# A change to a kernel

A Trainium2 kernel in Tile for eight cores. Each change is traced through the code before it is run; then its result is given, and at the end why.

## The inputs

From the reference program:

~~~python
kernel_name = 'mk_pixart_resid_d1_seqx_r8_0818f0'
~~~

The reference program's inputs, by name, type and shape, before any split over the cores:

~~~text
x: bfloat16 [2, 512, 128]
cond_1024: bfloat16 [2, 128]
ctx_1024: bfloat16 [2, 32, 128]
L0_xcond_attn1_wq: bfloat16 [128, 1024]
L0_xcond_attn1_wk: bfloat16 [128, 1024]
L0_xcond_attn1_wv: bfloat16 [128, 1024]
L0_xcond_attn1_wo: bfloat16 [1024, 128]
L0_xcond_attn1_bo: bfloat16 [128]
L0_xcond_attn2_wq: bfloat16 [128, 1024]
L0_xcond_attn2_wk: bfloat16 [128, 1024]
L0_xcond_attn2_wv: bfloat16 [128, 1024]
L0_xcond_attn2_wo: bfloat16 [1024, 128]
L0_xcond_attn2_bo: bfloat16 [128]
L0_xcond_ff_w1: bfloat16 [128, 1024]
L0_xcond_ff_b1: bfloat16 [1024]
L0_xcond_ff_w2: bfloat16 [512, 128]
L0_xcond_ff_b2: bfloat16 [128]
L0_xcond_norm1_w: bfloat16 [128, 256]
L0_xcond_norm1_b: bfloat16 [256]
L0_xcond_norm2_w: bfloat16 [128, 256]
L0_xcond_norm2_b: bfloat16 [256]
L0_xcond_norm3_w: bfloat16 [128, 256]
L0_xcond_norm3_b: bfloat16 [256]
L0_ffn_router_w: bfloat16 [8, 128]
L0_ffn_router_b: bfloat16 [8]
L0_ffn_w1: bfloat16 [8, 128, 512]
L0_ffn_b1: bfloat16 [8, 512]
L0_ffn_w2: bfloat16 [8, 512, 128]
L0_ffn_b2: bfloat16 [8, 128]
L0_ffn_gamma: bfloat16 [128]
L0_ffn_beta: bfloat16 [128]
~~~

## The kernel

This version passes the check below. Lines that stand in the diff are not repeated here, as marked.

~~~python
import concourse.bass as bass
import concourse.tile as tile
from concourse import mybir
from concourse.masks import make_identity
F32 = mybir.dt.float32
# ... lines 6 to 13 stand in the diff
        "cond_1024": ("core_a", None),
        "ctx_1024": ("core_a", None, None),
    }
def kernel(tc, ins, outs):
# ... lines 18 to 27 stand in the diff
        nc.allow_low_precision(reason="bf16 operands"),
    ):
        def sb(shape, dt, name):
            return wp.tile(shape, dt, name=name)
        def mm1(shape, dt, name):
# ... lines 33 to 336 stand in the diff
            cc.wait_inc(recv, 16, acquire=[every[:]])
        nc.sync.dma_start(out=out.rearrange("b (p j) d -> p b j d", j=4), in_=every[:].rearrange("p (b j) d -> p b j d", j=4))
~~~

## The check

Each version is built for the chip and then run in the instruction-level simulator with its race detector on. The run must end, and the outputs must be finite and agree with the reference within bounds. A version can fail by a data race, a semaphore race, a deadlock, NaN or inf, wrong values, a read of memory that it has not written, or a refusal by the build. The simulator fills memory that was never written with NaN and refuses most reads of bytes that still belong to an earlier tile. Tile gives a tile its slot at its first write; tiles of one tag take their slots in the order in which the code first writes them, while other ready work may be reordered; a deadlock over slots is found when the kernel is built. The race detector takes semaphore waits and drains, with what follows from them, as order. Queue order serves between TensorE's matmuls and transposes, except in the row-tile case below; on another engine it does not order a compute instruction's write after an earlier compute instruction's read, whatever the distance. It also counts as data races, when nothing orders them, two engines on one PSUM bank and 32-partition quadrant, reads included; two matmuls from different row tiles of one tiling mode into one bank and quadrant; and two Pool instructions in which different Q7 cores both read or both write the same 16 partitions, the cores being counted from each operand's start partition. A wait on an engine's compute instruction covers its earlier compute instructions. Most reads of SBUF or PSUM bytes last written under another tensor's name are refused, padding included.

## Change 1, to the kernel above

~~~diff
--- before.py
+++ after.py
@@ -6,8 +6,8 @@
 BF = mybir.dt.bfloat16
 ACT = mybir.ActivationFunctionType
 OP = mybir.AluOpType
-AX = mybir.AxisListType
 EPS = 1e-5
+P = "L0_xcond_"
 def input_shard_spec():
     return {
         "x": ("core_a", None, None),
@@ -18,10 +18,9 @@
     nc = tc.nc
     PE, V, S, G = nc.tensor, nc.vector, nc.scalar, nc.gpsimd
     out = outs[0]
-    P = "L0_xcond_"
     with (
         tc.sbuf_pool(name="w", bufs=1) as wp,
-        tc.sbuf_pool(name="rot", bufs=2) as rp,
+        tc.sbuf_pool(name="rot", bufs=3) as rp,
         tc.psum_pool(name="psc", bufs=2) as psc,
         tc.psum_pool(name="pmm", bufs=3) as pmm,
         tc.psum_pool(name="pr", bufs=1) as pr,
@@ -33,304 +32,456 @@
             return pmm.tile(shape, dt, name=name, tag="mm")
         def mm2(shape, dt, name):
             return psc.tile(shape, dt, name=name, tag="sc")
-        def mm(o, l, r, start=True, stop=True, skip=False):
-            return PE.matmul(o, l, r, start=start, stop=stop, skip_group_check=skip)
-        pid = nc.sync.partition_id()
-        S.preload_act_table_set("natural_log_exp_and_others")
-        xk = sb([128, 4, 128], BF, "xk")
-        xo = sb([128, 128], BF, "xo")
-        xsrc = ins["x"][0].rearrange("(p j) d -> p j d", j=4)
-        nc.scalar.dma_start(out=xk[:], in_=xsrc)
-        def load_w(name, shape, eng, tname):
-            t = sb(shape, BF, tname)
-            src = ins[name]
-            eng.dma_start(out=t[:], in_=src[:, :])
-            return t
-        rows = sb([1, 5120], BF, "rows")
-        rowoff = {}
-        off = 0
-        def load_row(key, ap, n, eng):
-            nonlocal off
-            rowoff[key] = (off, n)
-            eng.dma_start(out=rows[0:1, off:off + n], in_=ap)
-            off += n
-        def row(key, a=0, n=None):
-            o, m = rowoff[key]
-            n = m - a if n is None else n
-            return rows[0:1, o + a:o + a + n]
-        load_row("cond", ins["cond_1024"][0:1, :], 128, nc.sync)
-        nw = sb([128, 3, 256], BF, "nw")
-        nc.sync.dma_start(out=nw[:, 0, :], in_=ins[P + "norm1_w"][:, :])
-        load_row("nb1", ins[P + "norm1_b"][None, :], 256, nc.sync)
-        jv = pid % 4
-        nc.sync.dma_start(out=xo[:, None, :], in_=xsrc[:, bass.ds(jv, 1), :])
-        wk1 = load_w(P + "attn1_wk", [128, 1024], nc.scalar, "wk1")
-        wq1 = load_w(P + "attn1_wq", [128, 1024], nc.sync, "wq1")
-        wv1 = load_w(P + "attn1_wv", [128, 1024], nc.scalar, "wv1")
-        wq2 = load_w(P + "attn2_wq", [128, 1024], nc.sync, "wq2")
-        ctx = sb([32, 128], BF, "ctx")
-        nc.sync.dma_start(out=ctx[:], in_=ins["ctx_1024"][0])
-        wk2 = load_w(P + "attn2_wk", [128, 1024], nc.sync, "wk2")
-        wv2 = load_w(P + "attn2_wv", [128, 1024], nc.sync, "wv2")
-        def load_c(name, ap, c, tname):
-            t = sb([128, c, 128], BF, tname)
-            nc.sync.dma_start(out=t[:], in_=ap.rearrange("(c p) d -> p c d", p=128))
-            return t
-        wo1 = load_c("wo1", ins[P + "attn1_wo"][:, :], 8, "wo1")
-        wo2 = load_c("wo2", ins[P + "attn2_wo"][:, :], 8, "wo2")
-        nc.sync.dma_start(out=nw[:, 1, :], in_=ins[P + "norm2_w"][:, :])
-        nc.sync.dma_start(out=nw[:, 2, :], in_=ins[P + "norm3_w"][:, :])
-        load_row("nb2", ins[P + "norm2_b"][None, :], 256, nc.sync)
-        load_row("nb3", ins[P + "norm3_b"][None, :], 256, nc.sync)
-        load_row("bo1", ins[P + "attn1_bo"][None, :], 128, nc.sync)
-        load_row("bo2", ins[P + "attn2_bo"][None, :], 128, nc.sync)
-        w1 = load_w(P + "ff_w1", [128, 1024], nc.sync, "w1")
-        w2 = load_c("w2", ins[P + "ff_w2"][:, :], 4, "w2")
-        load_row("fb1", ins[P + "ff_b1"][None, :], 1024, nc.sync)
-        load_row("fb2", ins[P + "ff_b2"][None, :], 128, nc.sync)
-        ew1 = sb([128, 512], BF, "ew1")
-        nc.sync.dma_start(out=ew1[:], in_=ins["L0_ffn_w1"][0])
-        ew2 = load_c("ew2", ins["L0_ffn_w2"][0], 4, "ew2")
-        load_row("eb1", ins["L0_ffn_b1"][0:1, :], 512, nc.sync)
-        load_row("eb2", ins["L0_ffn_b2"][0:1, :], 128, nc.sync)
-        load_row("gam", ins["L0_ffn_gamma"][None, :], 128, nc.sync)
-        load_row("bet", ins["L0_ffn_beta"][None, :], 128, nc.sync)
-        ident = sb([128, 128], BF, "ident")
-        make_identity(nc, ident[:])
-        ones = sb([1, 512], BF, "ones")
-        V.memset(ones[:], 1.0)
-        vext = sb([128, 4, 16, 65], BF, "vext")
-        G.memset(vext[:, :, :, 64:65], 1.0)
-        qbd = sb([128, 8, 256], BF, "qbd")
-        G.memset(qbd[:], 0.0)
-        k2bd = sb([128, 8, 64], BF, "k2bd")
-        G.memset(k2bd[:], 0.0)
-        v2bd = sb([128, 8, 128], BF, "v2bd")
-        G.memset(v2bd[:], 0.0)
-        hsel = sb([128, 4], BF, "hsel")
-        G.memset(hsel[:], 0.0)
-        for i in range(4):
-            G.memset(hsel[32 * i:32 * i + 32, i:i + 1], 1.0)
-        pc = mm1([128, 8], F32, "pc")
-        mm(pc[:, 0:1], row("cond"), ones[0:1, 0:1])
-        condT = sb([128, 1], BF, "condT")
-        S.copy(condT[:], pc[:, 0:1])
-        emb = sb([128, 6], F32, "emb")
-        def adaln_cols(i):
-            pe = mm1([128, 8], F32, "pe%d" % i)
+        def mm(o, l, r, start=True, stop=True, skip=False, tr=None):
+            return PE.matmul(o, l, r, start=start, stop=stop, skip_group_check=skip, is_transpose=tr)
+        every = sb([128, 8, 128], BF, "every")
+        mine = sb([128, 128], BF, "mine")
+        with tc.manual_schedule():
+            pid = V.partition_id()
+            jv = V.snap(pid % 4)
+            S.preload_act_table_set("natural_log_exp_and_others")
+            xk = sb([128, 4, 128], BF, "xk")
+            nc.sync.dma_start(out=xk[:], in_=ins["x"][0].rearrange("(p j) d -> p j d", j=4))
+            rows = sb([1, 4096], BF, "rows")
+            rowoff = {}
+            pos = [0]
+            def load_row(key, ap, n, eng):
+                rowoff[key] = pos[0]
+                eng.dma_start(out=rows[0:1, pos[0]:pos[0] + n], in_=ap)
+                pos[0] += n
+            def row(key, a=0, n=128):
+                o = rowoff[key] + a
+                return rows[0:1, o:o + n]
+            wk1 = sb([128, 1024], BF, "wk1")
+            wq1 = sb([128, 1024], BF, "wq1")
+            wv1 = sb([128, 1024], BF, "wv1")
+            nw = sb([128, 3, 256], BF, "nw")
+            H = (slice(0, 512), slice(512, 1024))
+            load_row("cond", ins["cond_1024"][0:1, :], 128, nc.sync)
+            nc.sync.dma_start(out=nw[:, 0, :], in_=ins[P + "norm1_w"][:, :])
+            nc.sync.dma_start(out=wk1[:, H[0]], in_=ins[P + "attn1_wk"][:, H[0]])
+            nc.sync.dma_start(out=wq1[:, H[0]], in_=ins[P + "attn1_wq"][:, H[0]])
+            nc.sync.dma_start(out=wv1[:, H[0]], in_=ins[P + "attn1_wv"][:, H[0]])
+            nc.sync.dma_start(out=wk1[:, H[1]], in_=ins[P + "attn1_wk"][:, H[1]])
+            nc.sync.dma_start(out=wq1[:, H[1]], in_=ins[P + "attn1_wq"][:, H[1]])
+            nc.sync.dma_start(out=wv1[:, H[1]], in_=ins[P + "attn1_wv"][:, H[1]])
+            ctx = sb([32, 128], BF, "ctx")
+            nc.sync.dma_start(out=ctx[:], in_=ins["ctx_1024"][0])
+            def load_w(name, n, tname):
+                t = sb([128, n], BF, tname)
+                nc.sync.dma_start(out=t[:], in_=name)
+                return t
+            def load_c(ap, c, tname):
+                t = sb([128, c, 128], BF, tname)
+                nc.sync.dma_start(out=t[:], in_=ap.rearrange("(c p) d -> p c d", p=128))
+                return t
+            wk2 = load_w(ins[P + "attn2_wk"][:, :], 1024, "wk2")
+            wq2 = load_w(ins[P + "attn2_wq"][:, :], 1024, "wq2")
+            wv2 = load_w(ins[P + "attn2_wv"][:, :], 1024, "wv2")
+            wo1 = load_c(ins[P + "attn1_wo"][:, :], 8, "wo1")
+            nc.sync.dma_start(out=nw[:, 1, :], in_=ins[P + "norm2_w"][:, :])
+            nc.sync.dma_start(out=nw[:, 2, :], in_=ins[P + "norm3_w"][:, :])
+            wo2 = load_c(ins[P + "attn2_wo"][:, :], 8, "wo2")
+            w1 = load_w(ins[P + "ff_w1"][:, :], 1024, "w1")
+            w2 = load_c(ins[P + "ff_w2"][:, :], 4, "w2")
+            ew1 = load_w(ins["L0_ffn_w1"][0], 512, "ew1")
+            ew2 = load_c(ins["L0_ffn_w2"][0], 4, "ew2")
+            z = sb([128, 128], BF, "z")
+            V.memset(z[:], 0.0)
+            ones = sb([1, 128], BF, "ones")
+            V.memset(ones[:], 1.0)
+            eps2 = sb([128, 2], F32, "eps2")
+            V.memset(eps2[:, 0:1], EPS * EPS)
+            V.memset(eps2[:, 1:2], EPS)
+            load_row("nb1", ins[P + "norm1_b"][None, :], 256, nc.gpsimd)
+            ident = sb([128, 128], BF, "ident")
+            make_identity(nc, ident[:])
+            vext = sb([128, 4, 16, 65], BF, "vext")
+            G.memset(vext[:, :, :, 64:65], 1.0)
+            load_row("bo1", ins[P + "attn1_bo"][None, :], 128, nc.gpsimd)
+            load_row("nb2", ins[P + "norm2_b"][None, :], 256, nc.gpsimd)
+            load_row("nb3", ins[P + "norm3_b"][None, :], 256, nc.gpsimd)
+            load_row("bo2", ins[P + "attn2_bo"][None, :], 128, nc.gpsimd)
+            load_row("fb1", ins[P + "ff_b1"][None, :], 1024, nc.gpsimd)
+            load_row("fb2", ins[P + "ff_b2"][None, :], 128, nc.gpsimd)
+            load_row("eb1", ins["L0_ffn_b1"][0:1, :], 512, nc.gpsimd)
+            load_row("eb2", ins["L0_ffn_b2"][0:1, :], 128, nc.gpsimd)
+            gam = sb([128, 128], BF, "gam")
+            G.dma_start(out=gam[:], in_=ins["L0_ffn_gamma"][None, :].to_broadcast([128, 128]))
+            bet = sb([128, 128], BF, "bet")
+            G.dma_start(out=bet[:], in_=ins["L0_ffn_beta"][None, :].to_broadcast([128, 128]))
+            k2bd = sb([128, 8, 64], BF, "k2bd")
+            G.memset(k2bd[:], 0.0)
+            v2bd = sb([128, 8, 128], BF, "v2bd")
+            G.memset(v2bd[:], 0.0)
+            hsel = sb([128, 4], BF, "hsel")
+            G.memset(hsel[:], 0.0)
+            for i in range(4):
+                G.memset(hsel[32 * i:32 * i + 32, i:i + 1], 1.0)
+            def warm(t, n, cols=4):
+                for _ in range(n):
+                    mm(t[:, 0:cols, :], z[:], z[:, None, :].to_broadcast([128, cols, 128]))
+            dm = mm2([128, 8, 128], F32, "dm0")
+            warm(dm, 5)
+            emb = sb([128, 6], F32, "emb")
+            condT = sb([128, 1], BF, "condT")
+            pc = mm1([128, 8], F32, "pc")
+            mm(pc[:, 0:1], row("cond"), ones[0:1, 0:1])
+            S.copy(condT[:], pc[:, 0:1])
+            def adaln_mm(i):
+                pe = mm1([128, 2], F32, "pe%d" % i)
+                for k in range(2):
+                    mm(pe[:, k:k + 1], nw[:, i, k * 128:(k + 1) * 128], condT[:], start=(k == 0), stop=False)
+                for k in range(2):
+                    mm(pe[:, k:k + 1], row("nb%d" % (i + 1), k * 128), ones[0:1, 0:1], start=False, stop=(k == 1))
+                return pe
+            def adaln_ev(i, pe):
+                V.tensor_scalar(emb[:, 2 * i:2 * i + 1], pe[:, 0:1], 1.0, None, OP.add)
+                V.tensor_copy(emb[:, 2 * i + 1:2 * i + 2], pe[:, 1:2])
+            def sc_(i):
+                return emb[:, 2 * i:2 * i + 1]
+            def sh_(i):
+                return emb[:, 2 * i + 1:2 * i + 2]
+            def lncol(var, n, mul, add):
+                l = rp.tile([128, 4], F32, name="lnv", tag="lnv")
+                S.activation(l[:, 0:n], var, ACT.Ln, bias=add, scale=mul)
+                return l
+            def rstd(dst, l, n):
+                S.activation(dst, l[:, 0:n], ACT.Exp, scale=-0.5)
+            st = sb([128, 5, 6], F32, "st")
+            mv = sb([128, 5, 2], F32, "mv")
+            xown = xk[:, bass.ds(jv, 1), :]
+            V.bn_stats(st[:, 4, :], xown)
+            V.bn_stats(st[:, 0, :], xk[:, 0, :])
+            V.bn_aggr(mv[:, 4, :], st[:, 4, :])
+            ro = sb([128, 2], F32, "ro")
+            rk = sb([128, 4], F32, "rk")
+            l = lncol(mv[:, 4, 1:2], 1, 1.0 + EPS, eps2[:, 0:1])
+            rstd(ro[:, 0:1], l, 1)
+            for t in range(1, 4):
+                V.bn_stats(st[:, t, :], xk[:, t, :])
+            for t in range(4):
+                V.bn_aggr(mv[:, t, :], st[:, t, :])
+            l = lncol(mv[:, 0:4, 1], 4, 1.0 + EPS, eps2[:, 0:1])
+            rstd(rk[:], l, 4)
+            nk = sb([128, 5, 128], BF, "nk")
+            V.tensor_scalar(nk[:, 4:5, :], xown, mv[:, 4, 0:1], ro[:, 0:1], OP.subtract, OP.mult)
+            pe = adaln_mm(0)
+            adaln_ev(0, pe)
+            wkT = sb([128, 8, 128], BF, "wkT")
+            qT = sb([128, 8, 128], BF, "qT")
+            qp = sb([128, 2, 2, 4, 128], BF, "qp")
+            hTo = sb([128, 128], BF, "hTo")
+            hT = sb([128, 4, 128], BF, "hT")
+            def wk_T(a):
+                pw = mm1([128, 4, 128], BF, "pwk%d" % a)
+                for c in range(4):
+                    PE.transpose(pw[:, c, :], wk1[:, (4 * a + c) * 128:(4 * a + c + 1) * 128], ident[:])
+                return pw
+            pw = wk_T(0)
+            S.copy(wkT[:, 0:4, :], pw[:])
+            warm(dm, 1)
+            po = mm1([128, 128], BF, "po")
+            PE.transpose(po[:], nk[:, 4, :], ident[:])
+            V.tensor_scalar(hTo[:], po[:], sc_(0), sh_(0), OP.mult, OP.add)
+            for t in range(4):
+                V.tensor_scalar(nk[:, t, :], xk[:, t, :], mv[:, t, 0:1], rk[:, t:t + 1], OP.subtract, OP.mult)
+            def q_mm(a):
+                pq = mm2([128, 4, 128], F32, "pq%d" % a)
+                for c in range(4):
+                    mm(pq[:, c, :], wq1[:, (4 * a + c) * 128:(4 * a + c + 1) * 128], hTo[:], start=(c == 0), stop=(c == 3))
+                return pq
+            def qp_mm(a):
+                pp = mm2([128, 2, 4, 128], F32, "pqp%d" % a)
+                for c in range(4):
+                    for g in range(2):
+                        sl = slice(64 * g, 64 * g + 64)
+                        mm(pp[:, g, c, :], wkT[sl, 4 * a + c, :], qT[sl, 4 * a + c, :], start=(c == 0), stop=(c == 3))
+                return pp
+            pq = q_mm(0)
+            S.copy(qT[:, 0:2, :], pq[:, 0:2, :])
+            S.copy(qT[:, 2:4, :], pq[:, 2:4, :])
+            pt = mm1([128, 4, 128], BF, "ptk")
+            for t in range(4):
+                PE.transpose(pt[:, t, :], nk[:, t, :], ident[:])
+            V.tensor_scalar(hT[:], pt[:], sc_(0), sh_(0), OP.mult, OP.add)
+            pp = qp_mm(0)
+            S.copy(qp[:, 0, 0], pp[:, 0])
+            V.tensor_copy(qp[:, 0, 1], pp[:, 1])
+            pw = wk_T(1)
+            def v_mm(a, t):
+                pv = mm1([128, 8, 64], F32, "pv")
+                mm(pv[:], hT[:, t, :], wv1[:, H[a]])
+                return pv
+            def v_ev(a, t, pv, eng=None):
+                dst = vext[:, t, 8 * a:8 * a + 8, 0:64]
+                if eng is S:
+                    S.copy(dst, pv[:])
+                else:
+                    V.tensor_copy(dst, pv[:])
+            att = sb([128, 16, 64], BF, "att")
+            attT = sb([128, 8, 128], BF, "attT")
+            sums = sb([128, 32], F32, "sums")
+            rec = sb([128, 32], F32, "rec")
+            def scores(a, g, t):
+                ps = mm2([128, 2, 4, 128], F32, "ps")
+                for i in ((0, 1) if g is None else (g,)):
+                    mm(ps[:, i], hT[:, t, :], qp[:, a, i])
+                return ps
+            def exps(ps, g):
+                e = rp.tile([128, 2, 4, 128], BF, name="e", tag="e")
+                if g is None:
+                    S.activation(e[:], ps[:], ACT.Exp, scale=0.125)
+                else:
+                    S.activation(e[:, g], ps[:, g], ACT.Exp, scale=0.125)
+                return e
+            def av(O, e, a, g, t):
+                for i in ((0, 1) if g is None else (g,)):
+                    for c in range(4):
+                        mm(O[i][:, c, :], e[:, i, c, :], vext[:, t, 8 * a + 2 * c + i, :],
+                           start=(t == 0 and c == 0), stop=(t == 3 and c == 3))
+            def normalize(O, a, g):
+                k = 8 * a + 4 * g
+                V.reciprocal(rec[:, k:k + 4], O[:, :, 64])
+                V.tensor_tensor(att[:].rearrange("p (a c g) d -> p a g c d", a=2, g=2)[:, a, g], O[:, :, 0:64],
+                                rec[:, k:k + 4, None].to_broadcast([128, 4, 64]), OP.mult)
+                V.tensor_copy(sums[:, k:k + 4], O[:, :, 64])
+            R = pr.tile([128, 128], F32, name="R")
+            def project(a, eng):
+                pa = mm1([128, 4, 128], BF, "pa%d" % a)
+                for c in range(4):
+                    h = 8 * a + 2 * c
+                    PE.transpose(pa[:, c, :], att[:, h:h + 2, :].rearrange("p a b -> p (a b)"), ident[:])
+                if eng is S:
+                    S.copy(attT[:, 4 * a:4 * a + 4, :], pa[:])
+                else:
+                    V.tensor_copy(attT[:, 4 * a:4 * a + 4, :], pa[:])
+                for c in range(4):
+                    mm(R[:], attT[:, 4 * a + c, :], wo1[:, 4 * a + c, :], start=False, stop=(a == 1 and c == 3))
+            ps0 = scores(0, None, 0)
+            e0 = exps(ps0, None)
+            pv = v_mm(0, 0)
+            v_ev(0, 0, pv)
+            ps1 = scores(0, None, 1)
+            V.tensor_copy(wkT[:, 4:8, :], pw[:])
+            pv = v_mm(0, 1)
+            v_ev(0, 1, pv)
+            e1 = exps(ps1, None)
+            pq = q_mm(1)
+            V.tensor_copy(qT[:, 4:8, :], pq[:])
+            O = [mm1([128, 4, 65], F32, "O%d" % g) for g in range(2)]
+            av(O, e0, 0, None, 0)
+            ps2 = scores(0, None, 2)
+            pv = v_mm(0, 2)
+            v_ev(0, 2, pv)
+            e2_ = exps(ps2, None)
+            pp = qp_mm(1)
+            V.tensor_copy(qp[:, 1, 0], pp[:, 0])
+            V.tensor_copy(qp[:, 1, 1], pp[:, 1])
+            av(O, e1, 0, None, 1)
+            ps3 = scores(0, None, 3)
+            pv = v_mm(0, 3)
+            v_ev(0, 3, pv)
+            e3 = exps(ps3, None)
+            av(O, e2_, 0, None, 2)
+            seq = [(g, t) for g in range(2) for t in range(4)]
+            pss = {0: scores(1, 0, 0)}
+            es = {0: exps(pss[0], 0)}
+            pv = v_mm(1, 0)
+            v_ev(1, 0, pv)
+            av(O, e3, 0, None, 3)
+            x0 = sb([128, 128], BF, "x0")
+            l = lncol(mv[:, 4, 1:2], 1, 1.0, eps2[:, 1:2])
+            rstd(ro[:, 1:2], l, 1)
+            pss[1] = scores(1, 0, 1)
+            es[1] = exps(pss[1], 0)
+            pv = v_mm(1, 1)
+            v_ev(1, 1, pv)
+            normalize(O[0], 0, 0)
+            pss[2] = scores(1, 0, 2)
+            es[2] = exps(pss[2], 0)
+            normalize(O[1], 0, 1)
+            pv = v_mm(1, 2)
+            v_ev(1, 2, pv)
+            O1 = [mm1([128, 4, 65], F32, "Ob0"), None]
+            av(O1, es[0], 1, 0, 0)
+            pss[3] = scores(1, 0, 3)
+            es[3] = exps(pss[3], 0)
+            V.tensor_scalar(x0[:, None, :], xown, mv[:, 4, 0:1], ro[:, 1:2], OP.subtract, OP.mult)
+            xo = sb([128, 128], BF, "xo")
+            V.tensor_copy(xo[:, None, :], xown)
+            pv = v_mm(1, 3)
+            v_ev(1, 3, pv)
+            av(O1, es[1], 1, 0, 1)
+            pss[4] = scores(1, 1, 0)
+            es[4] = exps(pss[4], 1)
+            mm(R[:], ident[:], x0[:], start=True, stop=False)
+            mm(R[:], ones[:], row("bo1"), start=False, stop=False)
+            av(O1, es[2], 1, 0, 2)
+            pss[5] = scores(1, 1, 1)
+            es[5] = exps(pss[5], 1)
+            project(0, V)
+            av(O1, es[3], 1, 0, 3)
+            normalize(O1[0], 1, 0)
+            O1[1] = mm1([128, 4, 65], F32, "Ob1")
+            av(O1, es[4], 1, 1, 0)
+            pss[6] = scores(1, 1, 2)
+            es[6] = exps(pss[6], 1)
+            av(O1, es[5], 1, 1, 1)
+            pcx = mm1([128, 32], BF, "pcx")
+            PE.transpose(pcx[:], ctx[:], ident[0:32, 0:32])
+            ctxT = sb([128, 32], BF, "ctxT")
+            V.tensor_copy(ctxT[:], pcx[:])
+            pss[7] = scores(1, 1, 3)
+            es[7] = exps(pss[7], 1)
+            pk2 = mm1([128, 2, 8, 32], F32, "pk2")
+            for c in range(8):
+                mm(pk2[:, 0, c, :], wk2[:, c * 128:(c + 1) * 128], ctxT[:], start=(c == 0), stop=False)
+            for c in range(8):
+                mm(pk2[:, 1, c, :], wv2[:, c * 128:(c + 1) * 128], ctxT[:], start=False, stop=(c == 7))
+            kv2 = sb([128, 2, 8, 32], BF, "kv2")
+            V.tensor_copy(kv2[:], pk2[:])
+            for g in range(2):
+                sl = slice(64 * g, 64 * g + 64)
+                G.tensor_copy(k2bd[sl, :, 32 * g:32 * g + 32], kv2[sl, 0])
+            v2v = v2bd[:].rearrange("p (c e) m -> p c e m", e=2)
+            kv2v = kv2[:, 1].rearrange("p (c e) m -> p c e m", e=2)
+            for g in range(2):
+                sl = slice(64 * g, 64 * g + 64)
+                for e in range(2):
+                    o = 64 * e + 32 * g
+                    G.tensor_copy(v2v[sl, :, e, o:o + 32], kv2v[sl, :, e, :])
+            pw2 = mm1([128, 8, 128], BF, "pwq2")
+            for c in range(8):
+                PE.transpose(pw2[:, c, :], wq2[:, c * 128:(c + 1) * 128], ident[:])
+            wq2T = sb([128, 8, 128], BF, "wq2T")
+            V.tensor_copy(wq2T[:], pw2[:])
+            av(O1, es[6], 1, 1, 2)
+            av(O1, es[7], 1, 1, 3)
+            normalize(O1[1], 1, 1)
+            dm = mm2([128, 8, 128], F32, "dm1")
+            pA = mm1([128, 512], F32, "pA")
+            for c in range(8):
+                mm(pA[:, 64 * c:64 * c + 64], wq2T[:, c, :], k2bd[:, c, :], start=(c == 0), stop=(c == 7))
+            project(1, S)
+            A = sb([128, 4, 128], BF, "A")
+            V.tensor_copy(A[:].rearrange("p a b -> p (a b)"), pA[:])
+            pe1_ = adaln_mm(1)
+            pe2_ = adaln_mm(2)
+            pB = mm1([128, 4, 128], F32, "pB")
+            for c in range(8):
+                mm(pB[:, c // 2, :], v2bd[:, c, :], wo2[:, c, :], start=(c == 0), stop=(c == 7))
+            Bv = sb([128, 4, 128], BF, "Bv")
+            class LN:
+                def __init__(self, src, name):
+                    self.src, self.name = src, name
+                    s6 = rp.tile([128, 6], F32, name="s6" + name, tag="s6")
+                    V.bn_stats(s6[:], src)
+                    self.m2 = rp.tile([128, 2], F32, name="m2" + name, tag="m2")
+                    V.bn_aggr(self.m2[:], s6[:])
+                    l = lncol(self.m2[:, 1:2], 1, 1.0, eps2[:, 1:2])
+                    self.r = rp.tile([128, 1], F32, name="r" + name, tag="r")
+                    rstd(self.r[:], l, 1)
+                    self.xc = sb([128, 128], BF, "xc" + name)
+                    V.tensor_scalar(self.xc[:], src, self.m2[:, 0:1], None, OP.subtract)
+                def norm(self):
+                    self.n = sb([128, 128], BF, "n" + self.name)
+                    V.tensor_scalar(self.n[:], self.xc[:], self.r[:], None, OP.mult)
+                def tr(self, i=None):
+                    p = mm1([128, 128], BF, "pn" + self.name)
+                    PE.transpose(p[:], self.n[:], ident[:])
+                    self.t = sb([128, 128], BF, "nT" + self.name)
+                    if i is None:
+                        V.tensor_copy(self.t[:], p[:])
+                    else:
+                        V.tensor_scalar(self.t[:], p[:], sc_(i), sh_(i), OP.mult, OP.add)
+            ln2 = LN(R[:], "2")
+            adaln_ev(1, pe1_)
+            ln2.norm()
+            ln2.tr(1)
+            warm(dm, 2)
+            V.tensor_copy(Bv[:], pB[:])
+            adaln_ev(2, pe2_)
+            pz = mm1([128, 4, 128], F32, "pz")
+            for c in range(4):
+                mm(pz[:, c, :], A[:, c, :], ln2.t[:], start=(c == 0), stop=(c == 3))
+            mm(R[:], ones[:], row("bo2"), start=False, stop=False, skip=True)
+            pgg = [mm2([128, 4, 128], F32, "pgate"), None]
+            e2 = sb([128, 4, 128], BF, "e2")
+            S.activation(e2[:], pz[:], ACT.Exp, scale=0.125)
+            warm(dm, 2)
+            psm = mm1([128, 16], F32, "psm")
+            for c in range(4):
+                mm(psm[:, 4 * c:4 * c + 4], e2[:, c, :], hsel[:], start=(c == 0), stop=(c == 3))
+            r2 = sb([128, 16], BF, "r2")
+            V.reciprocal(r2[:], psm[:])
+            V.tensor_copy(sums[:, 16:32], psm[:])
+            prb = mm1([128, 4, 128], BF, "prb")
+            for c in range(4):
+                mm(prb[:, c, :], r2[:, 4 * c:4 * c + 4, None].to_broadcast([128, 4, 32]), ident[:], tr=True)
+            a2 = sb([128, 4, 128], BF, "a2")
             for k in range(2):
-                mm(pe[:, k:k + 1], nw[:, i, k * 128:(k + 1) * 128], condT[:], start=(k == 0), stop=False)
-                mm(pe[:, k:k + 1], row("nb%d" % (i + 1), k * 128, 128), ones[0:1, 0:1], start=False, stop=(k == 1))
-            V.tensor_scalar(emb[:, 2 * i:2 * i + 1], pe[:, 0:1], 1.0, None, OP.add)
-            V.tensor_copy(emb[:, 2 * i + 1:2 * i + 2], pe[:, 1:2])
-        def sc_(i):
-            return emb[:, 2 * i:2 * i + 1]
-        def sh_(i):
-            return emb[:, 2 * i + 1:2 * i + 2]
-        adaln_cols(0)
-        def rsqrt_cols(dst, var, n, mul, add):
-            l = rp.tile([128, 8], F32, name="lnv", tag="lnv")
-            S.activation(l[:, 0:n], var, ACT.Ln, bias=add, scale=mul)
-            S.activation(dst, l[:, 0:n], ACT.Exp, scale=-0.5)
-        st = sb([128, 5, 6], F32, "st")
-        mv = sb([128, 5, 2], F32, "mv")
-        for t in range(4):
-            V.bn_stats(st[:, t, :], xk[:, t, :])
-            V.bn_aggr(mv[:, t, :], st[:, t, :])
-        rk = sb([128, 4], F32, "rk")
-        eps2 = sb([128, 2], F32, "eps2")
-        V.memset(eps2[:, 0:1], EPS * EPS)
-        V.memset(eps2[:, 1:2], EPS)
-        rsqrt_cols(rk[:], mv[:, 0:4, 1], 4, 1.0 + EPS, eps2[:, 0:1])
-        V.bn_stats(st[:, 4, :], xo[:])
-        V.bn_aggr(mv[:, 4, :], st[:, 4, :])
-        ro = sb([128, 2], F32, "ro")
-        rsqrt_cols(ro[:, 0:1], mv[:, 4, 1:2], 1, 1.0 + EPS, eps2[:, 0:1])
-        rsqrt_cols(ro[:, 1:2], mv[:, 4, 1:2], 1, 1.0, eps2[:, 1:2])
-        nk = sb([128, 5, 128], BF, "nk")
-        for t in range(4):
-            V.tensor_scalar(nk[:, t, :], xk[:, t, :], mv[:, t, 0:1], rk[:, t:t + 1], OP.subtract, OP.mult)
-        V.tensor_scalar(nk[:, 4, :], xo[:], mv[:, 4, 0:1], ro[:, 0:1], OP.subtract, OP.mult)
-        x0 = sb([128, 128], BF, "x0")
-        V.tensor_scalar(x0[:], xo[:], mv[:, 4, 0:1], ro[:, 1:2], OP.subtract, OP.mult)
-        hT = sb([128, 5, 128], BF, "hT")
-        pt = mm1([128, 5, 128], BF, "ptk")
-        for t in range(5):
-            PE.transpose(pt[:, t, :], nk[:, t, :], ident[:])
-        V.tensor_scalar(hT[:], pt[:], sc_(0), sh_(0), OP.mult, OP.add)
-        wkT = sb([128, 8, 128], BF, "wkT")
-        pw = mm1([128, 8, 128], BF, "pwk")
-        for c in range(8):
-            PE.transpose(pw[:, c, :], wk1[:, c * 128:(c + 1) * 128], ident[:])
-        S.copy(wkT[:], pw[:])
-        pq = mm2([128, 8, 128], F32, "pq")
-        for c in range(8):
-            mm(pq[:, c, :], wq1[:, c * 128:(c + 1) * 128], hT[:, 4, :], start=(c % 4 == 0), stop=(c % 4 == 3))
-        for a in range(2):
-            eng = (S.copy, V.tensor_copy)
-            for g in range(2):
-                eng[g](qbd[64 * g:64 * g + 64, 4 * a:4 * a + 4, 128 * g:128 * g + 128], pq[64 * g:64 * g + 64, 4 * a:4 * a + 4, :])
-        qp = sb([128, 16, 128], BF, "qp")
-        for a in range(2):
-            pp = mm2([128, 8, 128], F32, "pqp")
-            for c in range(4):
-                mm(pp[:, 2 * c:2 * c + 2, :], wkT[:, 4 * a + c, :], qbd[:, 4 * a + c, :], start=(c % 2 == 0), stop=(c % 2 == 1))
-            S.copy(qp[:, 8 * a:8 * a + 4, :], pp[:, 0:4, :])
-            V.tensor_copy(qp[:, 8 * a + 4:8 * a + 8, :], pp[:, 4:8, :])
-        for t in range(4):
-            for a in range(2):
-                pv = mm1([128, 8, 64], F32, "pv")
-                mm(pv[:], hT[:, t, :], wv1[:, a * 512:(a + 1) * 512])
-                V.tensor_copy(vext[:, t, 8 * a:8 * a + 8, 0:64], pv[:])
-        R = pr.tile([128, 128], F32, name="R")
-        mm(R[:], ident[:], x0[:], start=True, stop=False)
-        mm(R[:], ones[0:1, 0:128], row("bo1"), start=False, stop=False)
-        att = sb([128, 16, 64], BF, "att")
-        attT = sb([128, 8, 128], BF, "attT")
-        sums = sb([128, 32], F32, "sums")
-        rec = sb([128, 32], F32, "rec")
-        for a in range(2):
-            O = [mm1([128, 4, 65], F32, "O%d" % b) for b in range(2)]
-            for t in range(4):
-                ps = mm2([128, 8, 128], F32, "ps")
-                for b in range(2):
-                    mm(ps[:, 4 * b:4 * b + 4, :], hT[:, t, :], qp[:, 8 * a + 4 * b:8 * a + 4 * b + 4, :])
-                e = rp.tile([128, 8, 128], BF, name="e", tag="e")
-                S.activation(e[:], ps[:], ACT.Exp, scale=0.125)
-                for h in range(8):
-                    mm(O[h // 4][:, h % 4, :], e[:, h, :], vext[:, t, 8 * a + h, :],
-                       start=(t == 0 and h % 4 == 0), stop=(t == 3 and h % 4 == 3))
-            for b in range(2):
-                h0 = 8 * a + 4 * b
-                V.tensor_copy(sums[:, h0:h0 + 4], O[b][:, :, 64])
-                V.reciprocal(rec[:, h0:h0 + 4], sums[:, h0:h0 + 4])
-                V.tensor_tensor(att[:, h0:h0 + 4, :], O[b][:, :, 0:64],
-                                rec[:, h0:h0 + 4, None].to_broadcast([128, 4, 64]), OP.mult)
-                pa = mm1([128, 2, 128], BF, "pa")
-                for k in range(2):
-                    PE.transpose(pa[:, k, :], att[:, h0 + 2 * k:h0 + 2 * k + 2, :].rearrange("p a b -> p (a b)"), ident[:])
-                c0 = h0 // 2
-                S.copy(attT[:, c0:c0 + 2, :], pa[:])
-                for k in range(2):
-                    mm(R[:], attT[:, c0 + k, :], wo1[:, c0 + k, :], start=False, stop=(c0 + k == 7))
-        adaln_cols(1)
-        adaln_cols(2)
-        pcx = mm1([128, 32], BF, "pcx")
-        PE.transpose(pcx[:], ctx[:], ident[0:32, 0:32])
-        ctxT = sb([128, 32], BF, "ctxT")
-        V.tensor_copy(ctxT[:], pcx[:])
-        pw2 = mm1([128, 8, 128], BF, "pwq2")
-        for c in range(8):
-            PE.transpose(pw2[:, c, :], wq2[:, c * 128:(c + 1) * 128], ident[:])
-        wq2T = sb([128, 8, 128], BF, "wq2T")
-        V.tensor_copy(wq2T[:], pw2[:])
-        pk2 = mm1([128, 8, 32], F32, "pk2")
-        for c in range(8):
-            mm(pk2[:, c, :], wk2[:, c * 128:(c + 1) * 128], ctxT[:], start=(c == 0), stop=(c == 7))
-        for g in range(2):
-            V.tensor_copy(k2bd[64 * g:64 * g + 64, :, 32 * g:32 * g + 32], pk2[64 * g:64 * g + 64])
-        pv2 = mm1([128, 8, 32], F32, "pv2")
-        for c in range(8):
-            mm(pv2[:, c, :], wv2[:, c * 128:(c + 1) * 128], ctxT[:], start=(c == 0), stop=(c == 7))
-        v2v = v2bd[:].rearrange("p (c e) m -> p c e m", e=2)
-        pv2v = pv2[:].rearrange("p (c e) m -> p c e m", e=2)
-        for g in range(2):
-            for e in range(2):
-                o = 64 * e + 32 * g
-                V.tensor_copy(v2v[64 * g:64 * g + 64, :, e, o:o + 32], pv2v[64 * g:64 * g + 64, :, e, :])
-        pA = mm1([128, 512], F32, "pA")
-        for c in range(8):
-            mm(pA[:, 64 * c:64 * c + 64], wq2T[:, c, :], k2bd[:, c, :], start=(c == 0), stop=(c == 7))
-        A = sb([128, 4, 128], BF, "A")
-        V.tensor_copy(A[:].rearrange("p a b -> p (a b)"), pA[:])
-        pB = mm1([128, 4, 128], F32, "pB")
-        for c in range(8):
-            mm(pB[:, c // 2, :], v2bd[:, c, :], wo2[:, c, :], start=(c == 0), stop=(c == 7))
-        Bv = sb([128, 4, 128], BF, "Bv")
-        V.tensor_copy(Bv[:], pB[:])
-        pg = mm1([128, 256], F32, "pg")
-        mm(pg[:], ones[0:1, 0:128], rows[0:1, rowoff["gam"][0]:rowoff["gam"][0] + 256])
-        gb = sb([128, 256], F32, "gb")
-        V.tensor_copy(gb[:], pg[:])
-        def ln_T(src, i, name, rs_mul=1.0):
-            s6 = rp.tile([128, 6], F32, name="s6" + name, tag="s6")
-            V.bn_stats(s6[:], src)
-            m2 = rp.tile([128, 2], F32, name="m2" + name, tag="m2")
+                V.tensor_tensor(a2[:, 2 * k:2 * k + 2], e2[:, 2 * k:2 * k + 2], prb[:, 2 * k:2 * k + 2], OP.mult)
+            for c in range(4):
+                mm(R[:], a2[:, c, :], Bv[:, c, :], start=False, stop=(c == 3), skip=True)
+            pgg = pgg[0]
+            pga = mm1([128, 4, 128], F32, "plin")
+            for c in range(4):
+                mm(pgg[:, c, :], row("fb1", 512 + c * 128), ones[:], start=(c == 0), stop=False)
+            for c in range(4):
+                mm(pga[:, c, :], row("fb1", c * 128), ones[:], start=(c == 0), stop=False)
+            warm(dm, 2)
+            ln3 = LN(R[:], "3")
+            S.preload_act_table_set("gelu_and_others")
+            ln3.norm()
+            ln3.tr(2)
+            warm(dm, 1)
+            for c in range(4):
+                mm(pgg[:, c, :], w1[:, 512 + c * 128:512 + (c + 1) * 128], ln3.t[:], start=False, stop=(c == 3))
+            for c in range(4):
+                mm(pga[:, c, :], w1[:, c * 128:(c + 1) * 128], ln3.t[:], start=False, stop=(c == 3))
+            mm(R[:], ones[:], row("fb2"), start=False, stop=False, skip=True)
+            mm(R[:], ident[:], xo[:], start=False, stop=False, skip=True)
+            gg = sb([128, 4, 128], F32, "gg")
+            ag = sb([128, 4, 128], BF, "ag")
+            for k in range(2):
+                S.activation(gg[:, 2 * k:2 * k + 2], pgg[:, 2 * k:2 * k + 2], ACT.Gelu)
+                V.tensor_tensor(ag[:, 2 * k:2 * k + 2], pga[:, 2 * k:2 * k + 2], gg[:, 2 * k:2 * k + 2], OP.mult)
+            S.preload_act_table_set("natural_log_exp_and_others")
+            pe1 = mm1([128, 4, 128], F32, "pe1")
+            for c in range(4):
+                mm(pe1[:, c, :], row("eb1", c * 128), ones[:], start=(c == 0), stop=False)
+            Y = mm1([128, 128], F32, "Y")
+            mm(Y[:], ones[:], row("eb2"), start=True, stop=False)
+            warm(dm, 2)
+            for c in range(4):
+                mm(R[:], ag[:, c, :], w2[:, c, :], start=False, stop=(c == 3), skip=True)
+            warm(dm, 3)
+            ln4 = LN(R[:], "4")
+            ln4.norm()
+            ln4.tr()
+            xsb = sb([128, 128], F32, "xsb")
+            V.tensor_tensor(xsb[:], R[:], bet[:], OP.add)
+            warm(dm, 1)
+            for c in range(4):
+                mm(pe1[:, c, :], ew1[:, c * 128:(c + 1) * 128], ln4.t[:], start=False, stop=(c == 3))
+            mm(Y[:], ident[:], ln4.n[:], start=False, stop=False)
+            hr = sb([128, 4, 128], BF, "hr")
+            S.activation(hr[:, 0:2], pe1[:, 0:2], ACT.Relu)
+            V.tensor_scalar(hr[:, 2:4], pe1[:, 2:4], 0.0, None, OP.max)
+            warm(dm, 1)
+            for c in range(4):
+                mm(Y[:], hr[:, c, :], ew2[:, c, :], start=False, stop=(c == 3))
+            s6 = rp.tile([128, 6], F32, name="s65", tag="s6")
+            V.bn_stats(s6[:], Y[:])
+            m2 = rp.tile([128, 2], F32, name="m25", tag="m2")
             V.bn_aggr(m2[:], s6[:])
-            r = rp.tile([128, 1], F32, name="r" + name, tag="r")
-            rsqrt_cols(r[:], m2[:, 1:2], 1, 1.0, eps2[:, 1:2])
-            n = sb([128, 128], BF, "n" + name)
-            V.tensor_scalar(n[:], src, m2[:, 0:1], r[:], OP.subtract, OP.mult)
-            p = mm1([128, 128], BF, "pn" + name)
-            PE.transpose(p[:], n[:], ident[:])
-            t = sb([128, 128], BF, "nT" + name)
-            if i is None:
-                V.tensor_copy(t[:], p[:])
-            else:
-                V.tensor_scalar(t[:], p[:], sc_(i), sh_(i), OP.mult, OP.add)
-            return n, t
-        _, h2T = ln_T(R[:], 1, "2")
-        mm(R[:], ones[0:1, 0:128], row("bo2"), start=False, stop=False, skip=True)
-        pz = mm1([128, 4, 128], F32, "pz")
-        for c in range(4):
-            mm(pz[:, c, :], A[:, c, :], h2T[:], start=(c == 0), stop=(c == 3))
-        e2 = sb([128, 4, 128], BF, "e2")
-        S.activation(e2[:], pz[:], ACT.Exp, scale=0.125)
-        psm = mm1([128, 16], F32, "psm")
-        for c in range(4):
-            mm(psm[:, 4 * c:4 * c + 4], e2[:, c, :], hsel[:], start=(c == 0), stop=(c == 3))
-        V.tensor_copy(sums[:, 16:32], psm[:])
-        r2 = sb([128, 16], BF, "r2")
-        V.reciprocal(r2[:], psm[:])
-        prb = mm1([128, 4, 128], F32, "prb")
-        r2x = sb([128, 16, 32], BF, "r2x")
-        V.tensor_copy(r2x[:], r2[:, :, None].to_broadcast([128, 16, 32]))
-        for c in range(4):
-            mm(prb[:, c, :], r2x[:, 4 * c:4 * c + 4, :].rearrange("p a b -> p (a b)"), ident[:], start=(c == 0), stop=(c == 3))
-        a2 = sb([128, 4, 128], BF, "a2")
-        V.tensor_tensor(a2[:], e2[:], prb[:], OP.mult)
-        for c in range(4):
-            mm(R[:], a2[:, c, :], Bv[:, c, :], start=False, stop=(c == 3), skip=True)
-        pga = mm2([128, 8, 128], F32, "pga")
-        for c in range(8):
-            mm(pga[:, c, :], row("fb1", c * 128, 128), ones[0:1, 0:128], start=(c % 4 == 0), stop=False)
-        _, h3T = ln_T(R[:], 2, "3")
-        mm(R[:], ones[0:1, 0:128], row("fb2"), start=False, stop=False, skip=True)
-        mm(R[:], ident[:], xo[:], start=False, stop=False, skip=True)
-        for c in (4, 5, 6, 7, 0, 1, 2, 3):
-            mm(pga[:, c, :], w1[:, c * 128:(c + 1) * 128], h3T[:], start=False, stop=(c % 4 == 3))
-        gg = sb([128, 4, 128], F32, "gg")
-        S.activation(gg[:], pga[:, 4:8, :], ACT.Gelu)
-        ag = sb([128, 4, 128], BF, "ag")
-        V.tensor_tensor(ag[:], pga[:, 0:4, :], gg[:], OP.mult)
-        for c in range(4):
-            mm(R[:], ag[:, c, :], w2[:, c, :], start=False, stop=(c == 3), skip=True)
-        pe1 = mm1([128, 4, 128], F32, "pe1")
-        for c in range(4):
-            mm(pe1[:, c, :], row("eb1", c * 128, 128), ones[0:1, 0:128], start=(c == 0), stop=False)
-        Y = mm1([128, 128], F32, "Y")
-        n4, n4T = ln_T(R[:], None, "4")
-        mm(Y[:], ones[0:1, 0:128], row("eb2"), start=True, stop=False)
-        mm(Y[:], ident[:], n4[:], start=False, stop=False)
-        for c in range(4):
-            mm(pe1[:, c, :], ew1[:, c * 128:(c + 1) * 128], n4T[:], start=False, stop=(c == 3))
-        hr = sb([128, 4, 128], BF, "hr")
-        V.tensor_scalar(hr[:], pe1[:], 0.0, None, OP.max)
-        for c in range(4):
-            mm(Y[:], hr[:, c, :], ew2[:, c, :], start=False, stop=(c == 3))
-        xsb = sb([128, 128], F32, "xsb")
-        V.tensor_tensor(xsb[:], R[:], gb[:, 128:256], OP.add)
-        s6 = rp.tile([128, 6], F32, name="s65", tag="s6")
-        V.bn_stats(s6[:], Y[:])
-        m2 = rp.tile([128, 2], F32, name="m25", tag="m2")
-        V.bn_aggr(m2[:], s6[:])
-        r = rp.tile([128, 1], F32, name="r5", tag="r")
-        rsqrt_cols(r[:], m2[:, 1:2], 1, 1.0, eps2[:, 1:2])
-        u = sb([128, 128], F32, "u")
-        V.scalar_tensor_tensor(u[:], Y[:], m2[:, 0:1], gb[:, 0:128], OP.subtract, OP.mult)
-        mine = sb([128, 128], BF, "mine")
-        V.scalar_tensor_tensor(mine[:], u[:], r[:], xsb[:], OP.mult, OP.add)
-        every = sb([128, 8, 128], BF, "every")
+            l = lncol(m2[:, 1:2], 1, 1.0, eps2[:, 1:2])
+            r = rp.tile([128, 1], F32, name="r5", tag="r")
+            rstd(r[:], l, 1)
+            u = sb([128, 128], F32, "u")
+            V.scalar_tensor_tensor(u[:], Y[:], m2[:, 0:1], gam[:], OP.subtract, OP.mult)
+            V.scalar_tensor_tensor(mine[:], u[:], r[:], xsb[:], OP.mult, OP.add)
         with tc.collective(replica_groups=[list(range(8))], shared_outs=[every[:]], sems=1) as cc:
             (recv,) = cc.sems
             cc.remote_dma_broadcast_einops(every[:], mine[:], remote_sem=recv, repeat="R p f -> S p R f")
~~~

### Trace

1. The diff, in order.
   - Constants: `AX` goes and `P` moves to module level.
   - Pools: `rot` goes to `bufs=3`; `psc` 2, `pmm` 3 and `pr` 1 stay.
   - `mm` gains `tr`; `every` and `mine` are allocated first; the body sits in `tc.manual_schedule()`.
   - Own rows are read from `xk` at a register offset on Vector.
   - Loads are split over the sync and gpsimd queues; `rows` is [1, 4096]; `gam` and `bet` are DMA broadcasts.
   - Warm matmuls go into `dm0` and `dm1`, tag "sc".
   - `qbd` goes; `qp_mm` uses 64-row operands.
   - Attention is software-pipelined over tags "sc", "mm" and "e".
   - `k2bd` and `v2bd` are filled by Pool from `kv2`.
   - `prb` becomes a bf16 transpose with a broadcast operand.
   - The layer norms become a class; the tail uses `gam`, `bet`.

2. `rows` space: 128+256+128+256+256+128+1024+128+512+128 = 2944, below 4096. Each `row(...)` key is loaded earlier in the code. `ones` is now 128 wide and every use needs at most 128.

3. PSUM space. The largest "sc" tile, [128, 8, 128] fp32, is 4096 bytes, so two slots take 4 banks. The "mm" tiles fit one bank each: 3. `R` takes 1. The total is 8 of 8.

4. Can "sc" lock up in fixed program order? First writes run dm0, pq0, pqp0, ps0, ps1, pq1, ps2, pqp1, ps3, pss0 to pss7, dm1, pgate. `pqp0` takes dm0's slot, last touched by the `warm(dm, 1)` before it. `ps1` needs pqp0's two copies, `pq1` needs `e0`, and `pqp1` needs `V.tensor_copy(qT[:, 4:8, :], pq[:])`; all are emitted earlier. In the middle, `pss[3]` needs an earlier exp. At the end `dm1` and `pgate` hold the two slots. No cycle arises.

5. Can "mm" lock up? `O0` and `O1` hold two slots while pv02, pv03, pv10, pv11 and pv12 pass through the third, each evicted by its `v_ev`. `Ob0` comes after both `normalize(O[..], 0, ..)`. `Ob1` follows `normalize(O1[0], 1, 0)`. The tightest place is pe1_, pe2_ and pB, all three live. Then `adaln_ev(1, pe1_)` precedes `ln2.tr(1)` on Vector, so pn2 finds a slot. `pz` follows once the scaling in `tr` has read pn2. At the tail pga, pe1 and Y are live, and `ag` frees pga before pn4. Slots come from a free pool, so this closes.

6. Tag "e", three slots. `e3` needs `av(O, e0, ...)`, which Tensor runs before scores for t=2. `es[2]` needs `av(O, e3, ...)`, emitted before `pss[1]`. `es[7]` needs `av(O1, es[4], ...)`, emitted before `pss[6]`. Every release precedes its claimant.

7. Row tiles: `mm(pp[:, g, c, :], wkT[sl, ...], qT[sl, ...])` uses rows 0-63 for g=0 and 64-127 for g=1. One g covers 4*128*4 = 2048 bytes, one whole bank, so the two row tiles never meet in a bank. `start=(c == 0)` falls once per bank, and later columns overwrite onto cleared bits, as the Trainium skill's PSUM page describes for a first matmul in a bank.

8. `R`: the starting matmul `mm(R[:], ident[:], x0[:], start=True, stop=False)` precedes `project(0, V)`. Later additions use `start=False` in a bank R alone owns. Closed.

9. Two engines on one bank: `hr` has Scalar reading `pe1[:, 0:2]` and Vector `pe1[:, 2:4]`, one bank. Within one tensor Tile serializes such a pair. The `pp` copies lie on separate banks.

10. Head order: scores use chunk 4a+c and half g, so head 8a+2c+g. `vext[:, t, 8 * a + 2 * c + i, :]` and the view `"p (a c g) d -> p a g c d"` agree.

11. `prb`: the stationary operand is `r2[..., None].to_broadcast([128, 4, 32])`, so the output row for head j holds that head's reciprocal by token. Its bf16 output matches the bf16 input, and slices of 256 bytes are word aligned. Whether the builder takes a 3-D stationary operand, or `xown` in `bn_stats`, is not printed; neither is counted.

12. Pool is next. The set-up ends with `G.memset(hsel[:], 0.0)` and then `G.memset(hsel[32 * i:32 * i + 32, i:i + 1], 1.0)`. Cores count from the start partition, so each of these small memsets runs on cores 0 and 1: i=0 on 0-31, i=1 on 32-63, i=2 on 64-95, i=3 on 96-127. The i=0 memset overwrites bytes of the full memset, so it must wait for it; that wait covers all earlier Pool compute work. Nothing after it waits on the four small ones before `psm` reads `hsel`.

13. The next Pool compute work is the new `G.tensor_copy(k2bd[sl, :, 32 * g:32 * g + 32], kv2[sl, 0])`. For g=0 it spans 0-63 on cores 0 to 3: cores 2 and 3 write 32-63. The i=1 memset wrote 32-63 with cores 0 and 1. For g=1 cores 2 and 3 write 96-127, where the i=3 memset used cores 0 and 1. So different Q7 cores write the same 16 partitions.

14. Is that pair ordered? The copy waits on Vector for `kv2`. That chain is `kv2`, `pk2`, `ctxT`, `pcx`, `ident`, `ctx`, plus earlier queue work on Vector and Tensor. Of Pool this needs `ident`, `vext` and the gpsimd row DMAs, all issued before `hsel`. The overwrite of `k2bd` needs only its memset, older than the full `hsel` memset already waited on, so that overwrite brings no fresh Pool wait. `hsel` shares no bytes with `k2bd`, so no tracked byte dependency exists. The GPSIMD page of the Trainium skill says consecutive Pool instructions are no barrier between cores. Nothing printed orders the pair.

15. Copies among themselves: g=0 and g=1 use cores 0 to 3 on disjoint halves, for reads and writes alike, and the two `e` trips use equal cores. These close. The replaced code put these copies on Vector, so the pair is new.

16. Weighing: slots, banks and head order hold. A pair with no printed order is the small `hsel` memsets against the Pool copies into `k2bd`, counted under the check's Pool rule whatever the elapsed time. The forecast is a data race. The remaining doubt is whether disjoint bytes count and whether Tile adds a wait not printed here.

Verdict before the run: it fails with a data race (chance of passing: 40 in 100).

### Result

The version was refused by the build.

~~~text
AssertionError: matmul: the stationary operand (lhsT) lowers to [[16, 128], [1, 4], [0, 32]], which must be a [K, M] pattern with exactly one free dimension (got 3 dims including the partition dim); slice or rearrange lhsT so its free dims merge (the compiler back end: "RHS AP can only have one free dimension")
~~~

## Trying a fix

The message gives the stationary operand of a matmul as `[[16, 128], [1, 4], [0, 32]]`. `[16, 128]` is the partition dimension of `r2`, whose row has 16 elements; `[1, 4]` is the slice `4 * c:4 * c + 4`; `[0, 32]` is `to_broadcast([128, 4, 32])`. A step of 0 cannot merge with a step of 1, so two free dimensions remain where one is allowed. The change set this off by deleting `r2x` and handing the broadcast to `mm(prb[:, c, :], ...)`. Step 11 named the doubt but did not count it. A repair can supply the repeated values as stored elements. Filling a [128, 16, 32] tile on Vector does so and keeps the bf16 transpose. The other printed stationary operands are plain slices or one merged run; `warm` broadcasts only the moving operand.

~~~diff
--- before.py
+++ after.py
@@ -416,8 +416,10 @@
             r2 = sb([128, 16], BF, "r2")
             V.reciprocal(r2[:], psm[:])
+            r2x = sb([128, 16, 32], BF, "r2x")
+            V.tensor_copy(r2x[:], r2[:, :, None].to_broadcast([128, 16, 32]))
             V.tensor_copy(sums[:, 16:32], psm[:])
             prb = mm1([128, 4, 128], BF, "prb")
             for c in range(4):
-                mm(prb[:, c, :], r2[:, 4 * c:4 * c + 4, None].to_broadcast([128, 4, 32]), ident[:], tr=True)
+                mm(prb[:, c, :], r2x[:, 4 * c:4 * c + 4, :].rearrange("p a b -> p (a b)"), ident[:], tr=True)
             a2 = sb([128, 4, 128], BF, "a2")
             for k in range(2):
~~~

Each slice of `r2x` is 4*32 = 128 contiguous elements, so the stationary operand has one free dimension, the form that the replaced kernel used. The tile adds 1024 bytes per partition, and the Vector copy follows the reciprocal in emitted order, so no slot cycle arises. The main risk is the fault that the refusal hid: step 13's small `hsel` memsets against the Pool copies into `k2bd`, on different Q7 cores. That leaves a pass about even. Chance of passing: 48 in 100.

The patched version passed the check.

The run confirms the cause and the cure: `r2x` holds the repeated reciprocals, so `lhsT` is legal, while `prb` stays a bf16 transpose. The build and the simulator accept it; the patched version was not run on a chip. The patch gives up the change's saving of one Vector copy and 1024 bytes per partition. No race was reported for the `hsel` memsets and the `k2bd` copies, which the patch leaves alone.

## Why change 1 failed

The rule that decides the case is in the message: lhsT must be [K, M] "with exactly one free dimension". Two neighbouring dims, each of more than one element, merge only when the outer step equals the inner step times the inner count. For the broadcast view that product is 0 * 32 = 0, while the outer step is 1.

The kernel before the change was protected by `V.tensor_copy(r2x[:], ...)`, which wrote the expansion out. Its slice then had steps 32 and 1, and 32 = 1 * 32 merges into one dim of 128.

The build refused the version, so no program exists.

The trace in hindsight. Step 11 reached the place and let it go. It wrote that whether the builder takes "a 3-D stationary operand" was not printed, and did not count it, after checking head order, dtype and alignment. Lowering the operand would have shown steps 1 and 0 that cannot merge.

The printed code hinted at the rule twice. The replaced `r2x` lines paid for a copy and then flattened the operand, and `project` flattens `att` with `.rearrange("p a b -> p (a b)")` before its transpose. The broadcast of `z` in `warm` is a moving operand, so it vouches for nothing here.

Steps 12 to 16 forecast a Pool race between the small `hsel` memsets and the copies into `k2bd`. The patched version keeps both, adds no order between them, and passed, so the forecast was wrong for this check. The run does not tell why. Of the doubts left in step 16, that disjoint bytes may not count has no support in the check's rule, which goes by partitions; that a wait not printed orders the pair stays open. Step 12 is also wrong that nothing waits on the small memsets before `psm`: the `pA` matmuls wait for the Pool copies into `k2bd`, which are later Pool work, and such a wait covers the earlier memsets. That wait comes after the copies, so it does not order the pair of step 13. In step 5, pv12 does not belong in the list: `v_mm(1, 2)` is emitted after both `normalize(O[..], 0, ..)`, the last uses of `O0` and `O1`, which only eases the slots. The recounted numbers of steps 2, 3 and 6 hold.

To carry over. When a change feeds a broadcast view straight into a matmul as lhsT in place of a written-out copy, lower the view to [step, count] pairs and check that its free dims merge into one. A legal moving operand of the same form does not show that the stationary one is legal.
